# A change to a kernel

A Trainium2 kernel in raw Bass. Each change is traced through the code before it is run; then its result is given, and at the end why.

## The inputs

From the reference program:

~~~python
kernel_name = 'mk_conv_attn_hybrid_d2_conv_nchw128_bec5f7'
~~~

The reference program's inputs, by name, type and shape:

~~~text
x: float32 [32, 128, 32, 32]
L0_conv_weight: float32 [128, 128, 3, 3]
L0_conv_bias: float32 [128]
L1_attn_rx_theta: float32 [8]
L1_attn_ry_theta: float32 [8]
L1_attn_w_comb: float32 [128, 128]
L1_attn_b_comb: float32 [128]
L1_attn_w1: float32 [512, 8]
L1_attn_b1: float32 [512]
L1_attn_w2: float32 [128, 512]
L1_attn_b2: float32 [128]
L1_attn_g1: float32 [128]
L1_attn_beta1: float32 [128]
L1_attn_g2: float32 [128]
L1_attn_beta2: float32 [128]
L1_ffn_router_w: float32 [128, 8]
L1_ffn_router_b: float32 [8]
L1_ffn_expert_w: float32 [8, 128, 128]
L1_ffn_expert_b: float32 [8, 128]
~~~

## The kernel

This version passes the check below. Parts that the changes do not touch are left out, as marked.

~~~python
import math
from contextlib import ExitStack
import numpy as np
import concourse.bass as bass
from concourse import mybir
F32 = mybir.dt.float32
F16 = mybir.dt.float16
BF16 = mybir.dt.bfloat16
I32 = mybir.dt.int32
ALU = mybir.AluOpType
ACT = mybir.ActivationFunctionType
AX = mybir.AxisListType
IMAGES, C, SIDE, TOKENS = 32, 128, 32, 1024
PADDED = SIDE + 2
GROUP_CHANNELS = 4
BLOCKS = TOKENS // 128
HALF = TOKENS // 2
HEADS, D = 16, 8
QUADS = HEADS // 4
FEATURES, HIDDEN, CHUNKS = 8, 512, 4
# ... lines 21 to 27 left out
SPLIT = 1024.0
SCORE_SCALE = 1.0 / (math.sqrt(D) * SPLIT * SPLIT)
DATA_SCALE = 512.0
WEIGHT_SCALE = 2.0 ** 14
TINY = 1e-30
EXPONENT_BITS = 0x7F800000
PAIR_PRODUCTS = ((0, 0), (0, 1), (1, 0))
ROUND = 1.5 * 2.0 ** 23
TURN_HI = 6.28125
TURN_LO = 2.0 * math.pi - 6.28125
HALF_SINE = (0.7071067781556869, -0.029462767169504807, 0.00036827228376790403,
             -2.1886103953064436e-06, 7.195782692868076e-09)
EPS = 1e-5
# ... lines 41 to 84 stand in the diff
        return tuple(OFFSET)
    return tuple(stage for stage, ahead in OFFSET.items() if 0 <= step + ahead < IMAGES)
def before(step, count):
    if isinstance(step, int):
        return sum(count(stages_of(s)) for s in range(FIRST, step))
    each = count(tuple(OFFSET))
    return step * each + (before(STEADY_FIRST, count) - STEADY_FIRST * each)
def conv_hybrid(nc, x, conv_w, conv_b, group_mean, identity, theta, ry, w_comb, b_comb, w1, b1, w2, b2,
                g1, beta1, g2, beta2, router_w, router_b, expert_w, expert_b, earlier, out):
    ctx = ExitStack()
    with ctx:
        def sb(name, shape, dtype=F32):
            return ctx.enter_context(nc.sbuf_tensor(name, shape, dtype))
# ... lines 98 to 110 left out
        bias_hidden = sb("bias_hidden", [128, CHUNKS])
        w_project = sb("w_project", [128, CHUNKS, C])
# ... lines 113 to 130 left out
        image = sb("image", [C, TOKENS])
# ... lines 132 to 137 left out
        tokens = [sb(f"tokens_of{n}", [128, BLOCKS, C]) for n in range(UNROLL)]
        normed = [sb(f"normed_of{n}", [128, BLOCKS, C]) for n in range(UNROLL)]
# ... lines 140 to 144 left out
        key_rows, query_rows = ([nc.dram_tensor(f"{name}_rows{n}", (2 * 128, TOKENS), F16, kind="Internal").ap()
                                 for n in range(2)] for name in ("key", "query"))
        keys = sb("keys", [128, QUADS, TOKENS], F16)
# ... lines 148 to 154 left out
        context = sb("context", [128, BLOCKS, C])
# ... lines 156 to 167 left out
        hidden = sb("hidden", [128, CHUNKS, HALF])
        gated = hidden[:].rearrange("p (n j) t -> p n j t", n=2)
# ... lines 170 to 175 left out
        x2 = sb("x2", [128, BLOCKS, C])
        normed3, normed3_t = context, context_t
# ... lines 178 to 191 left out
        mixed = x2
# ... lines 193 to 199 left out
        bank = ctx.enter_context(nc.psum_tensor("bank", [128, HALF], F32))
# ... lines 201 to 206 left out
        job_ready = sem("job_ready")
        job_taken = sem("job_taken")
# ... lines 209 to 212 left out
        keys_moved = [sem(f"keys{n}_moved") for n in range(2)]
# ... lines 214 to 224 left out
        normed2_ready, x2_ready = sem("normed2_ready"), sem("x2_ready")
        feature_ready = sem("feature_ready")
        normed3_ready, normed3_split = sem("normed3_ready"), sem("normed3_split")
# ... lines 228 to 233 left out
        loads = [(raw_conv, conv_w), (bias_conv, conv_b.rearrange("c one -> one c").broadcast_to([128, C])),
                 (mean_of_group, group_mean), (ident, identity),
                 (shift, theta), (ry_angle[:, 0, :], ry), (w_combine, w_comb), (bias_combine, b_comb),
                 (w_hidden_rest[:, 0, :], w1), (bias_hidden, b1), (w_project, w2), (bias_project, b2), (gain1, g1),
                 (offset1, beta1), (gain2, g2), (offset2, beta2), (w_router, router_w),
                 (bias_router, router_b), (raw_expert, expert_w), (bias_expert, expert_b),
                 (is_earlier, earlier)]
        FILLS = 10
        MOVES = 4
        def everywhere(row):
            return row[:, :].unsqueeze(1).broadcast_to([128, BLOCKS // 2, row.shape[1]])
        def blocks_of(half):
            return slice(4 * half, 4 * half + 4)
# ... lines 247 to 253 stand in the diff
                engine.wait_ge(semaphore, value)
        def steps(engine, body):
            for step in range(FIRST, STEADY_FIRST):
                body(step, step % UNROLL)
            with engine.Fori(STEADY_FIRST, STEADY_END - UNROLL + 1, UNROLL) as first:
                for n in range(UNROLL):
                    body(first + n, (STEADY_FIRST + n) % UNROLL)
            for step in range(STEADY_END, LAST + 1):
                body(step, step % UNROLL)
        block = ctx.enter_context(nc.Block())
        @block.sync
        def _(sp):
            for tile, source in loads:
                sp.dma_start(tile if isinstance(tile, bass.AP) else tile[:], source).then_inc(weights_loaded, 16)
            sp.wait_ge(w_hidden_split, 1)
            for pairing in range(PARTS * PARTS):
                sp.dma_start(w_hidden[FEATURES * pairing:FEATURES * (pairing + 1), :],
                             w_hidden_part[:, pairing % PARTS, :]).then_inc(w_hidden_stacked, 16)
            def spill_keys(which):
                for n in range(2):
                    sp.dma_start(key_rows[which].rearrange("(h n s) t -> n h s t", n=2, s=2 * D)[n],
                                 turned[:, which, :]).then_inc(spill_done[which], 16)
                    sp.dma_start(query_rows[which].rearrange("(h n d) t -> n h d t", n=2, d=D)[n],
                                 turned[:, which, :]).then_inc(spill_done[which], 16)
            def move_keys(which):
                for q in range(2):
                    quad = 2 * which + q
                    for tile, rows_of in ((keys, key_rows[which]), (queries, query_rows[which])):
                        sp.dma_start(tile[:, quad, :],
                                     rows_of.rearrange("(n q s) t -> q n s t", q=2, s=STRIP)[q]) \
                            .then_inc(keys_moved[which], 16)
            def step_program(step, phase):
                stages = stages_of(step)
                jobs, base, where = job_counter(step)
                if "tail" in stages:
                    sp.wait_ge(job_taken, base + where["image", 1, 0] + 1)
                    sp.dma_start(out[step + OFFSET["tail"], :, :], image_out[:]).then_inc(image_stored, 16)
                if "attend" in stages:
                    if "tail" not in stages:
                        wait(sp, scores_ready, step * PAIRS)
                    sp.wait_ge(spill_done[1], 16 * MOVES * step + 16 * MOVES)
# ... lines 295 to 301 stand in the diff
                    for which in range(2):
                        sp.wait_ge(job_taken, base + where["key", which, 0] + 1)
                        spill_keys(which)
                    sp.wait_ge(spill_done[0], 16 * MOVES * at + 16 * MOVES)
                    move_keys(0)
            steps(sp, step_program)
            sp.wait_ge(image_stored, 16 * IMAGES)
        @block.tensor
        def _(pe):
            pe.wait_ge(weights_loaded, 16 * len(loads))
            pe.wait_ge(filled, FILLS)
            pe.wait_ge(w_hidden_stacked, 16 * PARTS * PARTS)
            pe.wait_ge(peaks_ready, 1)
# ... lines 315 to 322 left out
            def score_group(image_at, phase, group):
                quad, half, blk = where_is(group)
# ... lines 325 to 327 left out
                for head in range(4):
                    rows = slice(STRIP * head, STRIP * (head + 1))
                    pair = 2 * phase + 2 * group + head // 2
                    last = nc.tensor.matmul(scores[pair % 3][:, head % 2 * HALF:(head % 2 + 1) * HALF],
                                            keys[rows, quad, 128 * blk:128 * (blk + 1)],
                                            queries[rows, quad, half * HALF:(half + 1) * HALF],
# ... lines 334 to 336 left out
            def sum_group(image_at, phase, group, scored):
                quad, half, blk = where_is(group)
                unit = group // 16
                if group % 32 == 0:
                    pe.wait_ge(values_ready[group // 32], image_at + 1)
                if group % 16 == 0:
                    wait(pe, sums_saved, image_at * QUADS + unit)
                if not scored:
                    pe.wait_ge(probs_ready, image_at * PAIRS + (2 * group + 2))
                for head in range(4):
                    pair = 2 * phase + 2 * group + head // 2
                    last = nc.tensor.matmul(sums_acc[STRIP * head:STRIP * (head + 1), :],
                                            values[:, blk, 8 * (quad // 2) + 2 * head + quad % 2, :],
                                            probs[:, pair % RING, head % 2 * HALF:(head % 2 + 1) * HALF],
                                            start=(group % 16 == 0), stop=(group % 16 == 15))
                if group % 16 == 15:
                    last.then_inc(sums_ready, 1)
# ... lines 354 to 360 stand in the diff
                    last = nc.tensor.matmul(to[:, 0:1], mean_of_group[:], channel_stats[:, 0:1], start=True, stop=True)
                elif kind == "spread":
                    pe.wait_ge(deviation_ready, at + 1)
                    last = nc.tensor.matmul(to[:, 0:1], mean_of_group[:], group_stats[:, 2:3], start=True, stop=True)
# ... lines 365 to 371 stand in the diff
                                                padded[:, of_data, row:row + SIDE // 2, tap % 3:tap % 3 + SIDE],
                                                start=(n == 0), stop=(n == 26))
                elif kind in ("tokens", "turn_context", "turn_tokens", "image"):
                    if kind == "turn_tokens":
                        pe.wait_ge(normed3_ready, 2 * at + i + 1)
                    elif kind == "image":
                        pe.wait_ge(mixed_ready, BLOCKS * at + 4 * i + 4)
                    source = {"turn_context": context, "turn_tokens": normed3, "image": mixed}
                    for n in range(4):
                        blk = 4 * i + n
                        piece = layer0[:, 128 * blk:128 * (blk + 1)] if kind == "tokens" else source[kind][:, blk, :]
                        last = nc.tensor.transpose(to[:, 128 * n:128 * (n + 1)], piece, ident[:])
                elif kind == "key":
# ... lines 385 to 390 left out
                elif kind == "context":
# ... lines 392 to 397 left out
                elif kind == "combine":
# ... lines 399 to 402 left out
                elif kind == "features":
# ... lines 404 to 408 left out
                elif kind == "turn_gates":
                    pe.wait_ge(gates_ready, at + 1)
                    last = nc.tensor.transpose(to[:, 0:128], gates_wide[:].rearrange("p z a e -> p (z a e)"), ident[:])
                elif kind == "hidden":
                    last = nc.tensor.matmul(to[:, :], w_hidden[:, 128 * j:128 * (j + 1)],
                                            feature_t[:, i * HALF:(i + 1) * HALF], start=True, stop=True)
                elif kind == "project":
                    for m in range(PROJECT_PARTS[j], PROJECT_PARTS[j + 1]):
                        n, chunk = m // CHUNKS, m % CHUNKS
                        last = nc.tensor.matmul(to[:, 128 * n:128 * (n + 1)], hidden[:, chunk, 128 * n:128 * (n + 1)],
                                                w_project[:, chunk, :],
                                                start=(chunk == 0), stop=(chunk == CHUNKS - 1))
                elif kind == "route":
                    for blk in range(BLOCKS):
                        last = nc.tensor.matmul(to[:, EXPERTS * blk:EXPERTS * (blk + 1)],
                                                normed3_t[:, 128 * blk:128 * (blk + 1)],
                                                w_router[:], start=True, stop=True)
                elif kind == "expert_bias":
                    last = nc.tensor.matmul(to[:, :], gates_t[:],
                                            bias_expert[:, 4 * i:4 * i + 4, :].rearrange("p a c -> p (a c)"),
                                            start=True, stop=True)
                elif kind == "expert":
                    if i % 4 == 0 and j == 0:
                        pe.wait_ge(normed3_split, 2 * at + (i // 4 + 1))
                    for of_data, of_weight in PAIR_PRODUCTS:
# ... lines 434 to 440 stand in the diff
                jobs, base, where = job_counter(step)
                for group in range(GROUPS):
                    scored = False
                    if group + 2 < GROUPS:
                        if "attend" in stages:
                            score_group(step, phase, group + 2)
                            scored = True
# ... lines 448 to 460 stand in the diff
        def _(act):
            GATE_GROUP = 42
            def step_program(step, phase):
                stages = stages_of(step)
                for pair in range(PAIRS):
                    if pair == 2 * GATE_GROUP and "finish" in stages:
                        act.wait_ge(below_ready, step + OFFSET["finish"] + 1)
                        nc.scalar.activation(weight[:], below[:], ACT.Exp).then_inc(weight_ready, 1)
                    if "attend" in stages:
                        act.wait_ge(scores_ready, step * PAIRS + (pair + 1))
                        at = 2 * phase + pair
                        nc.scalar.activation(probs[:, at % RING, :], scores[at % 3][:, :], ACT.Exp,
                                             scale=SCORE_SCALE).then_inc(probs_ready, 1)
            steps(act, step_program)
        @block.gpsimd
        def _(pool):
# ... lines 477 to 487 left out
            def layer_rstd(layer, at, half):
                blocks = blocks_of(half)
                pool.wait_ge(stats_ready[layer], 2 * at + (half + 1))
# ... lines 491 to 494 left out
            def scale_x1(at, half):
                part = normed1[:, blocks_of(half), :]
                pool.wait_ge(normed1_ready, 2 * at + (half + 1))
                nc.gpsimd.tensor_tensor(part, part, everywhere(gain1), ALU.mult).then_inc(x1_scaled, 1)
                pool.wait_ge(x1_scaled, 2 * at + (half + 1))
                nc.gpsimd.tensor_tensor(x1_bias[:, blocks_of(half), :], part, everywhere(offset1_bias),
                                        ALU.add).then_inc(x1_bias_ready, 1)
            def add_x2(at, phase, half):
                part = normed2[:, blocks_of(half), :]
                pool.wait_ge(normed2_ready, 2 * at + (half + 1))
                link(nc.gpsimd.tensor_tensor(part, part, everywhere(gain2), ALU.mult))
                nc.gpsimd.tensor_tensor(x2[:, blocks_of(half), :], part, tokens[phase][:, blocks_of(half), :],
                                        ALU.add).then_inc(x2_ready, 1)
            def mix(base, where, blk):
                pool.wait_ge(job_taken, base + (where["expert", blk, 1] + 1))
# ... lines 510 to 514 left out
                                        ALU.add).then_inc(mixed_ready, 1)
            def make_angle(at, phase, half):
                blocks = blocks_of(half)
                pool.wait_ge(normed_ready, 2 * at + (half + 1))
                nc.gpsimd.tensor_tensor(angle[:, blocks, :], normed[phase][:, blocks, :], everywhere(shift),
                                        ALU.add).then_inc(angle_ready, 1)
            def bias_residuals(at, phase, half):
                blocks = blocks_of(half)
                pool.wait_ge(angle_ready, 2 * at + (half + 1))
                nc.gpsimd.tensor_tensor(normed[phase][:, blocks, :], normed[phase][:, blocks, :],
                                        everywhere(bias_combine), ALU.add).then_inc(normed_biased, 1)
                link(nc.gpsimd.tensor_tensor(tokens[phase][:, blocks, :], tokens[phase][:, blocks, :],
                                             everywhere(offset2), ALU.add))
            def step_program(step, phase):
# ... lines 529 to 541 stand in the diff
                    layer_rstd(3, finish, 0)
                    add_x2(finish, finish_phase, 1)
                    layer_rstd(3, finish, 1)
                if "pre" in stages:
                    pool.wait_ge(job_taken, base + (where["spread", 0, 0] + 1))
                    link(nc.gpsimd.tensor_tensor(group_rstd[:, 0:1], group_stats[:, 3:4], eps[:, 0:1], ALU.add))
                    nc.gpsimd.tensor_tensor(group_rstd[:, 1:2], group_rstd[:, 0:1], minus_half[:, 0:1],
                                            ALU.pow).then_inc(group_rstd_ready, 1)
                if "conv" in stages:
                    layer_rstd(0, conv, 0)
                    layer_rstd(0, conv, 1)
                    make_angle(conv, conv_phase, 0)
                    make_angle(conv, conv_phase, 1)
                if "finish" in stages:
# ... lines 556 to 564 stand in the diff
                    layer_rstd(1, step, 0)
                if "finish" in stages:
                    mix(base, where, 4)
                if "attend" in stages:
                    scale_x1(step, 0)
                if "finish" in stages:
                    mix(base, where, 5)
                    mix(base, where, 6)
                pool.sem_clear(pool_step)
            steps(pool, step_program)
        @block.vector
        def _(dve):
            done = [0]
# ... lines 578 to 595 left out
            def split(whole, parts, rest):
                link(nc.vector.tensor_copy(parts[0], whole))
                link(nc.vector.tensor_tensor(rest, whole, parts[0], ALU.subtract))
                link(nc.vector.tensor_copy(parts[1], rest))
                link(nc.vector.tensor_tensor(rest, rest, parts[1], ALU.subtract))
                return nc.vector.tensor_copy(parts[2], rest)
# ... lines 602 to 617 left out
            for n, raw in enumerate((raw_conv, raw_expert)):
# ... lines 619 to 633 left out
            for n, (raw, parts) in enumerate(((raw_conv, w_conv[:].rearrange("p v t c -> p v (t c)")),
                                              (raw_expert, w_expert[:]))):
                link(nc.vector.tensor_scalar(parts[:, 0, :], raw, weight_scale[:, n:n + 1], None, ALU.mult))
                nc.vector.scalar_tensor_tensor(parts[:, 1, :], raw, weight_scale[:, n:n + 1], parts[:, 0, :],
# ... lines 638 to 641 left out
            def channel_moments(at):
                dve.wait_ge(image_loaded, 16 * at + 16)
                nc.vector.bn_stats(pixel_stats[:, 0, :], image[:, 0:HALF])
                link(nc.vector.bn_stats(pixel_stats[:, 1, :], image[:, HALF:TOKENS]))
                nc.vector.bn_aggr(channel_stats[:], pixel_stats[:].rearrange("p a s -> p (a s)")).then_inc(moments_ready, 1)
            def normalise_image(at, part):
                by_row = layer0[:].rearrange("p (r c) -> p r c", c=SIDE)
                high, low = (padded[:, n, 1:SIDE + 1, 1:SIDE + 1] for n in range(2))
                if part == 0:
                    dve.wait_ge(group_rstd_ready, at + 1)
                    link(nc.vector.tensor_scalar(layer0[:], image[:], group_stats[:, 0:1], group_rstd[:, 1:2],
                                                 ALU.subtract, ALU.mult))
                elif part == 1:
                    link(nc.vector.tensor_scalar(high, by_row, DATA_SCALE, None, ALU.mult))
                else:
                    nc.vector.scalar_tensor_tensor(low, by_row, DATA_SCALE, high, ALU.mult,
                                                   ALU.subtract).then_inc(padded_ready, 1)
            def token_moments(layer, source, blocks, ends_half):
                for blk in blocks:
                    last = nc.vector.bn_stats(block_stats[:, layer, blk, :], source[:, blk, :])
                link(last)
                for blk in blocks:
                    last = nc.vector.bn_aggr(token_stats[:, layer, blk, :], block_stats[:, layer, blk, :])
                if ends_half:
                    last.then_inc(stats_ready[layer], 1)
            def normalise(layer, at, half, source, target):
                dve.wait_ge(rstd_ready[layer], 2 * at + (half + 1))
                for blk in range(4 * half, 4 * half + 4):
                    last = nc.vector.tensor_scalar(target[:, blk, :], source[:, blk, :], token_stats[:, layer, blk, 0:1],
                                                   rstd[:, layer, blk:blk + 1], ALU.subtract, ALU.mult)
                return last
# ... lines 673 to 689 left out
            def cosine_part(part, at):
                w, square, to = angle, turns, cosine
                if part == 0:
                    dve.wait_ge(angle_ready, 2 * at + 2)
                    link(nc.vector.tensor_scalar(turns, w, 1.0 / (2.0 * math.pi), ROUND, ALU.mult, ALU.add))
                elif part == 1:
                    link(nc.vector.tensor_scalar(turns, turns, ROUND, None, ALU.subtract))
                elif part == 2:
                    link(nc.vector.scalar_tensor_tensor(w, turns, -TURN_HI, w, ALU.mult, ALU.add))
                elif part == 3:
                    link(nc.vector.scalar_tensor_tensor(w, turns, -TURN_LO, w, ALU.mult, ALU.add))
                elif part == 4:
                    link(nc.vector.tensor_tensor(square, w, w, ALU.mult))
                elif part == 5:
                    link(nc.vector.tensor_scalar(to, square, HALF_SINE[4], None, ALU.mult))
                elif part < 9:
                    link(nc.vector.scalar_tensor_tensor(to, to, HALF_SINE[9 - part], square, ALU.add, ALU.mult))
                elif part == 9:
                    link(nc.vector.scalar_tensor_tensor(w, to, HALF_SINE[0], w, ALU.add, ALU.mult))
                elif part == 10:
                    link(nc.vector.tensor_tensor(square, w, w, ALU.mult))
                else:
                    link(nc.vector.tensor_scalar(to, square, -1.0, 1.0, ALU.mult, ALU.add))
            def cosine_products(first, end):
                by_head = scratch[:, 2, :].rearrange("p (h d) -> p h d", d=D)
                cos = [by_head[:, :, d] for d in range(D)]
                for d in range(first, end):
                    if d == 1:
                        nc.vector.tensor_tensor(product[:, :, 0], cos[1], cos[2], ALU.mult)
                        link(nc.vector.tensor_tensor(product[:, :, 1], cos[0], cos[1], ALU.mult))
                    else:
                        if d + 1 < D:
                            nc.vector.tensor_tensor(product[:, :, 0], product[:, :, 0], cos[d + 1], ALU.mult)
                        link(nc.vector.tensor_tensor(product[:, :, d], product[:, :, d - 1], cos[d], ALU.mult))
            def split_products(part):
                if part == 0:
# ... lines 726 to 739 left out
            def rank_experts(part):
                other, own = (logits[:].unsqueeze(2).broadcast_to(all_pairs),
                              logits[:].unsqueeze(3).broadcast_to(all_pairs))
                if part == 0:
                    link(nc.vector.tensor_reduce(top[:], logits[:], axis=AX.X, op=ALU.max))
                    nc.vector.tensor_tensor(below[:], logits[:], top[:].unsqueeze(2).broadcast_to(gate_shape),
                                            ALU.subtract).then_inc(below_ready, 1)
                    link(nc.vector.tensor_tensor(tied[:], other, own, ALU.is_equal))
                elif part == 1:
                    nc.vector.tensor_tensor(ahead_of[:], other, own, ALU.is_gt)
                    link(nc.vector.tensor_tensor(tied[:], tied[:], is_earlier[:].unsqueeze(1).broadcast_to(all_pairs),
                                                 ALU.mult))
                else:
                    link(nc.vector.tensor_tensor(ahead_of[:], ahead_of[:], tied[:], ALU.add))
                    link(nc.vector.tensor_reduce(rank[:], ahead_of[:], axis=AX.X, op=ALU.add))
            def weigh_experts(at):
                dve.wait_ge(weight_ready, at + 1)
                link(nc.vector.scalar_tensor_tensor(chosen[:], rank[:], float(CHOSEN), weight[:], ALU.is_lt, ALU.mult))
                link(nc.vector.tensor_reduce(chosen_sum[:], chosen[:], axis=AX.X, op=ALU.add))
                link(nc.vector.reciprocal(chosen_inv[:], chosen_sum[:]))
                nc.vector.tensor_tensor(gates, chosen[:], chosen_inv[:].unsqueeze(2).broadcast_to(gate_shape),
                                        ALU.mult).then_inc(gates_ready, 1)
# ... lines 762 to 764 left out
            def split_normed3(half):
                columns = slice(half * HALF, (half + 1) * HALF)
                high, low = (normed3_halves[:, n, columns] for n in range(2))
                link(nc.vector.tensor_scalar(high, normed3_t[:, columns], DATA_SCALE, None, ALU.mult))
                nc.vector.scalar_tensor_tensor(low, normed3_t[:, columns], DATA_SCALE, high, ALU.mult,
                                               ALU.subtract).then_inc(normed3_split, 1)
            def save_sums(at, unit):
                which, half = unit // 2, unit % 2
                dve.wait_ge(sums_ready, QUADS * at + (unit + 1))
                nc.vector.tensor_copy(sums[:, which, half * HALF:(half + 1) * HALF],
                                      sums_acc[:, :]).then_inc(sums_saved, 1)
            def take(step, phase, base, stage, kind, i, j, number):
                at = step + OFFSET[stage]
                kept = (phase + OFFSET[stage]) % UNROLL
# ... lines 779 to 782 left out
                def taken(instruction):
                    instruction.then_inc(job_taken, 1)
                def before_that(semaphore, value):
                    wait(dve, semaphore, value)
                if kind == "key":
                    before_that(spill_done[i], 16 * MOVES * at)
                elif kind == "image" and i == 0:
                    before_that(image_stored, 16 * at)
                elif kind == "combine" and i == 0:
                    before_that(normed_biased, 2 * at + 2)
                elif kind == "project":
                    before_that(x1_bias_ready, 2 * at + (i + 1))
                elif kind == "expert" and j == 0:
                    before_that(mixed_ready, BLOCKS * at + (i - 1))
                dve.wait_ge(job_ready, base + (number + 1))
                if kind == "mean":
                    taken(nc.vector.tensor_copy(group_stats[:, 0:1], frm[:, 0:1]))
                    dve.wait_ge(job_taken, base + (number + 1))
# ... lines 801 to 804 left out
                elif kind == "spread":
                    taken(nc.vector.tensor_copy(group_stats[:, 3:4], frm[:, 0:1]))
                elif kind == "conv":
                    taken(nc.vector.scalar_tensor_tensor(layer0[:, columns], frm[:, :], unscale[:, 0:1],
                                                         image[:, columns], ALU.mult, ALU.add))
                elif kind == "tokens":
                    taken(nc.vector.tensor_tensor(tokens[kept][:, blocks, :], by_token, everywhere(bias_conv), ALU.add))
                elif kind == "key":
                    taken(nc.vector.tensor_copy(turned[:, i, :], frm[:, :].bitcast(F16)))
                elif kind == "context":
# ... lines 815 to 818 left out
                    taken(nc.vector.tensor_tensor(
                        context[:, 2 * i:2 * i + 2, :].rearrange("p a (h q d) -> p (a h) q d", q=2, d=D),
                        by_pair[:, :, 0:2 * (D + 1)].rearrange("p h (q e) -> p h q e", q=2)[:, :, :, 0:D],
                        inverse.unsqueeze(3).broadcast_to([128, 16, 2, D]), ALU.mult))
                elif kind == "turn_context":
                    taken(nc.vector.tensor_copy(context_t[:, columns], frm[:, :]))
                elif kind == "combine":
                    taken(nc.vector.tensor_tensor(attended[:, blocks, :], by_token, normed[kept][:, blocks, :], ALU.add))
                elif kind == "features":
                    taken(nc.vector.tensor_copy(feature_t[:], frm[0:STACK, :].bitcast(BF16)))
                elif kind == "hidden":
                    taken(nc.vector.tensor_scalar(hidden[:, j, :], frm[:, :], bias_hidden[:, j:j + 1], 0.0,
                                                  ALU.add, ALU.max))
                elif kind == "project":
                    taken(nc.vector.tensor_tensor(projected[:, blocks, :], by_token, x1_bias[:, blocks, :], ALU.add))
                elif kind == "turn_tokens":
                    taken(nc.vector.tensor_copy(normed3_t[:, columns], frm[:, :]))
                elif kind == "route":
# ... lines 837 to 839 left out
                elif kind == "turn_gates":
                    taken(nc.vector.tensor_copy(gates_t[:], frm[0:BLOCKS * EXPERTS, 0:128]))
                elif kind == "expert_bias":
                    taken(nc.vector.tensor_tensor(mixed[:, blocks, :], by_token, x2[:, blocks, :], ALU.add))
                elif kind == "expert":
                    taken(nc.vector.tensor_tensor(
                        gated[:, i % 2, j, :].rearrange("p (a c) -> p a c", a=4), by_token,
                        gates_unscaled[:, i, 4 * j:4 * j + 4].unsqueeze(2).broadcast_to([128, 4, C]), ALU.mult))
                elif kind == "image":
                    taken(nc.vector.tensor_copy(image_out[:, columns], frm[:, :]))
            def step_program(step, phase):
                stages = stages_of(step)
                jobs, base, where = job_counter(step)
                done[0] = 0
                pre, conv, keyed, finish = (step + OFFSET[stage] for stage in ("pre", "conv", "keys", "finish"))
                kept = (phase + OFFSET["conv"]) % UNROLL
# ... lines 856 to 864 stand in the diff
                        if group == 56:
                            made("combine", 0, 1)
                            token_moments(1, attended, range(0, 4), True)
                        if group == 58:
                            normalise(1, step, 0, attended, normed1).then_inc(normed1_ready, 1)
                    if "finish" in stages:
                        if group == 6:
                            made("combine", 1, 1)
                            token_moments(1, attended, range(4, 8), True)
                        if group == 8:
                            normalise(1, finish, 1, attended, normed1).then_inc(normed1_ready, 1)
                        if group == 10:
                            feature_cosines(finish)
                        if group == 11:
                            stack_features()
                        if group == 20:
                            made("project", 0, 2)
                            token_moments(2, projected, range(0, 2), False)
                        if group == 21:
# ... lines 884 to 961 stand in the diff
def kernel(x, L0_conv_weight, L0_conv_bias, L1_attn_rx_theta, L1_attn_ry_theta, L1_attn_w_comb, L1_attn_b_comb,
           L1_attn_w1, L1_attn_b1, L1_attn_w2, L1_attn_b2, L1_attn_g1, L1_attn_beta1, L1_attn_g2, L1_attn_beta2,
           L1_ffn_router_w, L1_ffn_router_b, L1_ffn_expert_w, L1_ffn_expert_b):
    import concourse.bacc as bacc
    from concourse.bass_utils import run_bass_kernel_spmd
    def rows(row, times=1):
        return np.tile(np.asarray(row)[None, :], (128, times))
    bias_blocks = np.zeros((BLOCKS, EXPERTS, BLOCKS, C), np.float32)
    for blk in range(BLOCKS):
        bias_blocks[blk, :, blk, :] = np.asarray(L1_ffn_expert_b)
    laid_out = {
        "x": np.asarray(x).reshape(IMAGES, C, TOKENS),
        "conv_w": np.asarray(L0_conv_weight).transpose(1, 2, 3, 0).reshape(C, 9 * C),
# ... lines 975 to 983 left out
        "b1": np.asarray(L1_attn_b1).reshape(CHUNKS, 128).T,
        "w2": np.asarray(L1_attn_w2).reshape(C, CHUNKS, 128).transpose(2, 1, 0),
# ... lines 986 to 994 left out
        "earlier": np.tile(np.tril(np.ones((EXPERTS, EXPERTS), np.float32), -1)[None], (128, 1, 1)),
# ... lines 996 to 998 left out
    for name, array in laid_out.items():
        array = np.ascontiguousarray(array)
        arrays[f"in_{name}"] = array
        args.append(nc.dram_tensor(f"in_{name}", array.shape, mybir.dt.from_np(array.dtype), kind="ExternalInput").ap())
# ... lines 1003 to 1006 left out
~~~

## The check

Each version is built for the chip and then run in the instruction-level simulator with its race detector on. The run must end, and the outputs must be finite and agree with the reference within bounds. A version can fail by a data race, a semaphore race, a deadlock, NaN or inf, wrong values, a read of memory that it has not written, or a refusal by the build. The simulator fills memory that was never written with NaN and refuses most reads of bytes that still belong to an earlier tile.

## Change 1, to the kernel above

~~~diff
--- before.py
+++ after.py
@@ -41,44 +41,44 @@
 FIRST, LAST = -3, IMAGES + 1
 OFFSET = {"pre": 3, "conv": 2, "keys": 1, "attend": 0, "finish": -1, "tail": -2}
 STEADY_FIRST, STEADY_END, UNROLL = 2, IMAGES - 3, 3
-MID, END = 0, 1
 def schedule():
-    jobs = [(0, END, "tail", "expert", 7, 1)]
-    jobs += [(1 + n, END, "finish", "context", 2 + n, 0) for n in range(2)]
-    jobs += [(3, END, "finish", "turn_context", 1, 0)]
-    jobs += [(4 + n, END, "finish", "combine", 1, n) for n in range(2)]
-    jobs += [(6 + n, END, "conv", "conv", 0, n) for n in range(5)]
-    jobs += [(11, END, "tail", "image", 1, 0)]
-    jobs += [(12, END, "finish", "features", 0, 0)]
-    jobs += [(13 + 7 * i + j, END, "finish", "hidden", i, j) for i in range(2) for j in range(CHUNKS)]
-    jobs += [(17 + 7 * i + n, END, "finish", "project", i, n) for i in range(2) for n in range(3)]
-    jobs += [(27 + n, END, "conv", "conv", 1, n) for n in range(5)]
-    jobs += [(32 + 3 * i, END, "finish", "turn_tokens", i, 0) for i in range(2)]
-    jobs += [(33 + i, END, "conv", "tokens", i, 0) for i in range(2)]
-    jobs += [(36, END, "finish", "route", 0, 0)]
-    jobs += [(37 + i, END, "keys", "key", i, 0) for i in range(2)]
-    jobs += [(39, MID, "pre", "mean", 0, 0), (40, MID, "pre", "spread", 0, 0)]
-    jobs += [(40, END, "finish", "turn_gates", 0, 0)]
-    jobs += [(41 + i, END, "finish", "expert_bias", i, 0) for i in range(2)]
-    jobs += [(at, END, "finish", "expert", n // 2, n % 2)
-             for n, at in enumerate((43, 44, 45, 46, 47, 48, 49, 53, 57, 58, 59, 60, 61, 62, 63))]
-    jobs += [(50 + n, END, "attend", "context", n, 0) for n in range(2)]
-    jobs += [(52, END, "attend", "turn_context", 0, 0)]
-    jobs += [(54 + n, END, "attend", "combine", 0, n) for n in range(2)]
-    jobs += [(56, END, "finish", "image", 0, 0)]
-    return sorted(jobs, key=lambda job: job[0:2])
+    jobs = [(0, "tail", "expert", 7, 1)]
+    jobs += [(1 + n, "finish", "context", 2 + n, 0) for n in range(2)]
+    jobs += [(3, "finish", "turn_context", 1, 0)]
+    jobs += [(4 + n, "finish", "combine", 1, n) for n in range(2)]
+    jobs += [(6 + n, "conv", "conv", 0, n) for n in range(5)]
+    jobs += [(11, "tail", "image", 1, 0)]
+    jobs += [(12, "finish", "features", 0, 0)]
+    jobs += [(13 + 7 * i + j, "finish", "hidden", i, j) for i in range(2) for j in range(CHUNKS)]
+    jobs += [(17 + 7 * i + n, "finish", "project", i, n) for i in range(2) for n in range(3)]
+    jobs += [(27 + n, "conv", "conv", 1, n) for n in range(4)]
+    jobs += [(31 + 3 * i, "finish", "turn_tokens", i, 0) for i in range(2)]
+    jobs += [(32 + i, "conv", "tokens", i, 0) for i in range(2)]
+    jobs += [(35, "finish", "route", 0, 0)]
+    jobs += [(36 + i, "keys", "key", i, 0) for i in range(2)]
+    jobs += [(38, "pre", "mean", 0, 0), (39, "pre", "spread", 0, 0)]
+    jobs += [(40, "finish", "turn_gates", 0, 0)]
+    jobs += [(41 + i, "finish", "expert_bias", i, 0) for i in range(2)]
+    jobs += [(at, "finish", "expert", n // 2, n % 2)
+             for n, at in enumerate((43, 44, 45, 46, 47, 48, 49, 53, 56, 57, 58, 60, 61, 62, 63))]
+    jobs += [(50 + n, "attend", "context", n, 0) for n in range(2)]
+    jobs += [(52, "attend", "turn_context", 0, 0)]
+    jobs += [(54 + n, "attend", "combine", 0, n) for n in range(2)]
+    jobs += [(59, "finish", "image", 0, 0)]
+    return sorted(jobs, key=lambda job: job[0])
 JOBS = schedule()
-LAST_PART = {"conv": 4, "combine": 1, "project": 2}
-CONV_PARTS = (0, 5, 10, 15, 21, 27)
+IN_PARTS = ("conv", "combine", "project")
+CONV_PARTS = ((0, 5, 10, 15, 21, 27), (0, 7, 14, 21, 27))
 PROJECT_PARTS = (0, 5, 10, 16)
-def is_whole(kind, j):
-    return j == LAST_PART.get(kind, j)
+def is_whole(kind, i, j):
+    parts = {"conv": len(CONV_PARTS[i % 2]) - 1, "combine": 2, "project": len(PROJECT_PARTS) - 1}
+    return j == parts.get(kind, j + 1) - 1
 def numbered(stages):
     out, number = [], 0
-    for group, position, stage, kind, i, j in JOBS:
+    for group, stage, kind, i, j in JOBS:
         if stage in stages:
-            out.append((group, position, stage, kind, i, j, number))
-            number += is_whole(kind, j)
+            out.append((group, stage, kind, i, j, number))
+            number += is_whole(kind, i, j)
     return out, number
 def stages_of(step):
     if not isinstance(step, int):
@@ -247,7 +247,7 @@
         def job_counter(step):
             jobs, _ = numbered(stages_of(step))
             base = before(step, lambda stages: numbered(stages)[1])
-            where = {(kind, i, j): number for _, _, _, kind, i, j, number in jobs}
+            where = {(kind, i, j): number for _, _, kind, i, j, number in jobs}
             return jobs, base, where
         def wait(engine, semaphore, value):
             if not isinstance(value, int) or value > 0:
@@ -295,7 +295,7 @@
                     move_keys(1)
                 if "pre" in stages:
                     if "conv" in stages:
-                        sp.wait_ge(job_taken, base + where["conv", 1, LAST_PART["conv"]] + 1)
+                        sp.wait_ge(job_taken, base + where["conv", 1, 3] + 1)
                     sp.dma_start(image[:], x[step + OFFSET["pre"], :, :]).then_inc(image_loaded, 16)
                 if "keys" in stages:
                     at = step + OFFSET["keys"]
@@ -354,7 +354,7 @@
             def job(step, base, where, stage, kind, i, j, number):
                 at = step + OFFSET[stage]
                 to = bank
-                if kind not in LAST_PART or j == 0:
+                if j == 0 or kind not in IN_PARTS:
                     wait(pe, job_taken, base + number)
                 if kind == "mean":
                     pe.wait_ge(moments_ready, at + 1)
@@ -365,7 +365,7 @@
                 elif kind == "conv":
                     if j == 0:
                         pe.wait_ge(padded_ready, at + 1)
-                    for n in range(CONV_PARTS[j], CONV_PARTS[j + 1]):
+                    for n in range(CONV_PARTS[i][j], CONV_PARTS[i][j + 1]):
                         tap, (of_weight, of_data) = n // 3, PAIR_PRODUCTS[n % 3]
                         row = i * SIDE // 2 + tap // 3
                         last = nc.tensor.matmul(to[:, :], w_conv[:, of_weight, tap, :],
@@ -434,7 +434,7 @@
                         last = nc.tensor.matmul(to[:, :], normed3_halves[:, of_data, 128 * i:128 * (i + 1)],
                                                 w_expert[:, of_weight, j * HALF:(j + 1) * HALF],
                                                 start=(of_data + of_weight == 0), stop=(of_data == 1))
-                if is_whole(kind, j):
+                if is_whole(kind, i, j):
                     last.then_inc(job_ready, 1)
             def step_program(step, phase):
                 stages = stages_of(step)
@@ -448,13 +448,10 @@
                     elif "keys" in stages:
                         score_group(step + 1, (phase + 1) % UNROLL, group + 2 - GROUPS)
                         scored = True
-                    for at, position, stage, kind, i, j, number in jobs:
-                        if at == group and position == MID:
-                            job(step, base, where, stage, kind, i, j, number)
                     if "attend" in stages:
                         sum_group(step, phase, group, scored)
-                    for at, position, stage, kind, i, j, number in jobs:
-                        if at == group and position == END:
+                    for at, stage, kind, i, j, number in jobs:
+                        if at == group:
                             job(step, base, where, stage, kind, i, j, number)
             steps(pe, step_program)
         @block.scalar
@@ -529,13 +526,18 @@
                 stages = stages_of(step)
                 jobs, base, where = job_counter(step)
                 done[0] = 0
-                finish, conv = step + OFFSET["finish"], step + OFFSET["conv"]
-                finish_phase, conv_phase = (phase + OFFSET["finish"]) % UNROLL, (phase + OFFSET["conv"]) % UNROLL
+                finish, keyed, conv = (step + OFFSET[stage] for stage in ("finish", "keys", "conv"))
+                finish_phase, keyed_phase, conv_phase = ((phase + OFFSET[stage]) % UNROLL
+                                                         for stage in ("finish", "keys", "conv"))
                 if "tail" in stages:
                     mix(base, where, 7)
                 if "finish" in stages:
                     layer_rstd(1, finish, 1)
                     scale_x1(finish, 1)
+                if "keys" in stages:
+                    bias_residuals(keyed, keyed_phase, 0)
+                    bias_residuals(keyed, keyed_phase, 1)
+                if "finish" in stages:
                     layer_rstd(2, finish, 0)
                     add_x2(finish, finish_phase, 0)
                     layer_rstd(2, finish, 1)
@@ -556,9 +558,6 @@
                     mix(base, where, 0)
                     mix(base, where, 1)
                     mix(base, where, 2)
-                if "conv" in stages:
-                    bias_residuals(conv, conv_phase, 0)
-                    bias_residuals(conv, conv_phase, 1)
                 if "finish" in stages:
                     mix(base, where, 3)
                 if "attend" in stages:
@@ -856,9 +855,6 @@
                 def made(*which):
                     dve.wait_ge(job_taken, base + (where[which] + 1))
                 for group in range(GROUPS):
-                    for at, position, stage, kind, i, j, number in jobs:
-                        if at == group and position == MID:
-                            take(step, phase, base, stage, kind, i, j, number)
                     if "attend" in stages:
                         if group == 1:
                             place_values(1, step, 0)
@@ -884,78 +880,77 @@
                             token_moments(2, projected, range(2, 4), True)
                         if group == 24:
                             normalise(2, finish, 0, projected, normed2).then_inc(normed2_ready, 1)
+                        if group == 26:
+                            dve.wait_ge(x2_ready, 2 * finish + 1)
+                            token_moments(3, x2, range(0, 4), True)
                         if group == 27:
                             made("project", 1, 2)
                             token_moments(2, projected, range(4, 8), True)
+                            normalise(3, finish, 0, x2, normed3).then_inc(normed3_ready, 1)
                         if group == 28:
-                            dve.wait_ge(x2_ready, 2 * finish + 1)
-                            token_moments(3, x2, range(0, 4), True)
-                        if group == 29:
                             normalise(2, finish, 1, projected, normed2).then_inc(normed2_ready, 1)
                         if group == 30:
-                            normalise(3, finish, 0, x2, normed3).then_inc(normed3_ready, 1)
-                        if group == 32:
                             dve.wait_ge(x2_ready, 2 * finish + 2)
                             token_moments(3, x2, range(4, 8), True)
+                        if group == 32:
+                            normalise(3, finish, 1, x2, normed3).then_inc(normed3_ready, 1)
                         if group == 34:
-                            normalise(3, finish, 1, x2, normed3).then_inc(normed3_ready, 1)
-                        if group == 35:
                             made("turn_tokens", 0, 0)
                             split_normed3(0)
-                        if group == 37:
+                        if group == 35:
+                            made("turn_tokens", 1, 0)
+                            split_normed3(1)
+                        if group == 36:
                             made("route", 0, 0)
                             rank_experts(0)
+                        if group == 37:
+                            rank_experts(1)
                         if group == 38:
-                            rank_experts(1)
+                            rank_experts(2)
                         if group == 39:
-                            rank_experts(2)
+                            weigh_experts(finish)
                         if group == 40:
-                            weigh_experts(finish)
-                        if group == 41:
                             unscale_gates(finish)
-                            split_normed3(1)
                     if "keys" in stages:
-                        if group in (13, 14):
-                            cosine_part(group - 5, keyed)
+                        if group == 5:
+                            cosine_part(9, keyed)
+                        if group == 7:
+                            cosine_part(10, keyed)
+                        if group == 9:
+                            cosine_part(11, keyed)
+                        if 12 <= group < 15:
+                            cosine_products(group - 11, group - 10)
                         if group == 16:
-                            cosine_part(10, keyed)
+                            cosine_products(4, 5)
                         if group == 17:
-                            cosine_part(11, keyed)
-                            cosine_products(1, 2)
+                            cosine_products(5, 7)
                         if group == 18:
-                            cosine_products(2, 4)
-                        if group == 19:
-                            cosine_products(4, 5)
-                        if group in (22, 23):
-                            cosine_products(group - 17, group - 16)
-                        if group == 25:
                             cosine_products(7, 8)
                             split_products(0)
-                        if group == 26:
+                        if group == 19:
                             split_products(1)
                         if group == 33:
                             place_values(0, step, 2)
                     if "pre" in stages:
-                        if group == 36:
+                        if group == 35:
                             channel_moments(pre)
-                        if 44 <= group < 47:
-                            normalise_image(pre, group - 44)
                     if "conv" in stages:
+                        if 2 <= group < 5:
+                            normalise_image(conv, group - 2)
                         if group in (41, 42):
                             half = group - 41
                             made("tokens", half, 0)
                             token_moments(0, tokens[kept], range(4 * half, 4 * half + 4), True)
-                        if group in (43, 45):
-                            half = (group - 43) // 2
+                        if group in (43, 44):
+                            half = group - 43
                             normalise(0, conv, half, tokens[kept], normed[kept]).then_inc(normed_ready, 1)
-                        if 49 <= group < 56:
-                            cosine_part(group - 49, conv)
-                        if group == 57:
-                            cosine_part(7, conv)
+                        for part, at in enumerate((46, 47, 48, 50, 53, 55, 57, 59, 61)):
+                            if group == at:
+                                cosine_part(part, conv)
                     if "attend" in stages and group % 16 == 15:
                         save_sums(step, group // 16)
-                    for at, position, stage, kind, i, j, number in jobs:
-                        if at == group and position == END and is_whole(kind, j):
+                    for at, stage, kind, i, j, number in jobs:
+                        if at == group and is_whole(kind, i, j):
                             take(step, phase, base, stage, kind, i, j, number)
                 dve.sem_clear(vector_step)
             steps(dve, step_program)
~~~

### Trace

1. Hunks in order.
   - `schedule()` drops MID/END. `conv` i=1 goes to 4 parts (27-30), turn_tokens to 31/34, tokens 32/33, route 35, key 36/37, mean 38, spread 39, image 0 to 59, and late experts move. `CONV_PARTS` and `is_whole` now depend on i.
   - `job_counter` unpacks 6-tuples.
   - The SP image load waits on `where["conv", 1, 3]`.
   - PE: bank wait, conv part range, `is_whole`, one job loop per group.
   - Pool: `bias_residuals` moves from conv to the start of the next step under "keys" (tokens, normed).
   - DVE: the MID loop goes; layer-3 statistics, gate work, cosines, products and `split_normed3` move; `normalise_image` moves from "pre" groups 44-46 to "conv" groups 2-4.

2. Part counts. `CONV_PARTS[0]` has 6 bounds, so 5 parts (groups 6-10). `CONV_PARTS[1]` has 5 bounds, so 4 parts (27-30), the last with j=3, which matches the SP key. Both cover n=0..26, with start at 0 and stop at 26. For other kinds `parts.get(kind, j + 1) - 1` equals j, so they are whole; combine ends at j=1, project at j=2. With expert i=7, `i % 2` keeps the eager `CONV_PARTS` index legal.

3. Can a job land inside a multi-part result in `bank`? By group: combine 4-5, conv 6-10, project 17-19 and 24-26, conv 27-30, combine 54-55. No other job carries these groups, and every group has at most one job. Parts with j>0 skip the `job_taken` wait, but nothing else writes the bank between them. Numbers agree on PE and DVE because both walk the same list.

4. `normalise_image(conv, ...)`. In step s, pre is image s+3; in step s+1, conv is the same image. First trip: step -3 loads image 0, takes moments at 35, mean at 38, spread at 39, and Pool raises `group_rstd_ready` to 1. Step -2 waits for `at + 1` = 1 at group 2. Could the next load overwrite `image` first? In step -2 SP waits for `job_taken` of conv (1,3), which follows the normalise and both reads of `image` by the conv takes. Group_stats column 0 is rewritten only by the mean at 38, later on DVE. Group_rstd is rewritten after spread 39.

5. `layer0` and `padded` at groups 2-4. PE last read `layer0` for tokens (groups 32, 33 of the previous step) and `padded` for conv (group 30). DVE waited on `job_ready` for each, so those reads are complete. The new conv at group 6 waits `padded_ready >= at + 1`, raised once per image at group 4. Both lifetimes shrink.

6. `bias_residuals(keyed)`. It waits `angle_ready >= 2*at + half + 1`, met by `make_angle` one step earlier. `keyed_phase` is (phase+1)%3, the slot that image had as conv phase (phase-1+1+2... taken at the earlier step: ((phase-1)+2)%3), equal. Concurrent DVE writes go to (phase+2)%3. Combine i=0 for that image comes a step later and waits `normed_biased >= 2*at + 2`. Its tokens are read by Pool's own `add_x2` two steps later, after a `link`.

7. Tokens slot reuse. conv and finish share slot (phase+2)%3. The takes at 32 and 33 write the halves of tokens that `add_x2(finish, 0)` and `add_x2(finish, 1)` must have read. DVE group 30 waits `x2_ready >= 2*finish + 2`, before 32. That wait closes it.

8. Layer-3 cycle question. Pool order: rstd(2,0), add_x2(0), rstd(2,1), rstd(3,0), add_x2(1), rstd(3,1). DVE 24 gives normed2 half 0; 26 waits x2 half 0 and raises stats 3. At 27 `token_moments(2, 4..8)` raises stats 2 half 1 before `normalise(3, 0)` waits; Pool then does rstd(2,1) and rstd(3,0). DVE 28 feeds add_x2(1), 30 raises stats 3 half 1, 32 normalises. PE turn_tokens 1 at 34 follows. `normed3` is `context`: its earlier reader, turn_context 1, was taken at 3, and its next writer is group 50. No cycle.

9. Gates. Route is taken at 35, `below_ready` at 36, and `weigh_experts` at 39 waits for `weight_ready`. ACT makes it after pair 83, that is group 41's scores, which PE issues at iteration 39 before the spread job. PE can reach 39: mean at 38 needs the key 1 take at 37 and moments from 35, and DVE takes mean before its own 39. `sum_group(39)` has no `sums_saved` wait. No deadlock with GATE_GROUP still 42.

10. `unscale_gates` at 40 now precedes the turn_gates take, which formerly proved that `gates` had been written. Does it wait itself? Its body is left out; it receives `finish`, consistent with a wait on `gates_ready`, but that cannot be confirmed. The Trainium skill says a DVE read after write without a semaphore is unsafe, so this is the least closed place. Its result is read at 43, after turn_gates and expert_bias takes chained through PE.

11. `split_normed3(1)` at 35 calls `made("turn_tokens", 1, 0)`, taken at 34. The halves' last PE readers are experts up to group 0, long taken. Expert 0 at 43 waits `normed3_split`.

12. Cosine order: parts 0-8 at 46..61, 9-11 at 5, 7, 9 next step, products 1-7 at 12, 13, 14, 16, 17 (two), 18. Every part appears once, in order, each linked. Part 0 waits both angle halves; Pool makes them after groups 43 and 44 and before any mix. Across `feature_cosines` at 10 only `cosine` stays live; before the change `angle`, `turns` and `cosine` all did. Aliases of `product` and its parts are left out; the products run at 12 instead of 17, a second unseen point. Keys at 36/37 read parts split at 18/19. The keys rows for quads 0 and 1 were last scored before group 32.

13. Late experts: (4,0) at 56 needs 3 mixes, (5,0) at 58 needs 4, (6,0) at 61 needs 5, (7,0) at 63 needs 6. Pool's `mix(3)` follows expert (3,1) at 53; rstd(1,step,0) has stats from 56; `mix(4)` follows 57; scale_x1 follows 58; `mix(5)` follows 60. Image 0 at 59 waits 4 mixes. All are available in time.

14. Steady loop: steps 2..28, 27 trips in threes, all stages present. At the tail, step 33 has only tail jobs, with the last image's mix 7 and image 1; no new key is looked up there.

15. Forecast: no printed line fails. The riskiest new access is the tokens write at 32, closed by the `x2_ready` wait at 30. Residual risk is the unseen `unscale_gates` wait and the unseen `product` aliases, either of which would appear as a data race. A pass is expected.

Verdict before the run: it passes the check (chance of passing: 84 in 100).

### Result

The version passed the check. It also gave the right result on a Trainium2 chip.

## Why change 1 passed

A near version failed with a data race:

~~~text
PsumBankConflict: PSUM bank conflict (core 0): PE WRITE(bank) and the earlier DVE READ(bank) both use PSUM bank 7, partitions 0-31, and nothing orders them: the earlier instruction is DVE instruction #311 and engine PE is only synchronized with DVE instructions through #308.
[cut]
~~~

From that version to this one:

~~~diff
--- before.py
+++ after.py
@@ -68,4 +68,5 @@
     return sorted(jobs, key=lambda job: job[0])
 JOBS = schedule()
+IN_PARTS = ("conv", "combine", "project")
 CONV_PARTS = ((0, 5, 10, 15, 21, 27), (0, 7, 14, 21, 27))
 PROJECT_PARTS = (0, 5, 10, 16)
@@ -354,5 +355,5 @@
                 at = step + OFFSET[stage]
                 to = bank
-                if j == 0 or kind == "expert":
+                if j == 0 or kind not in IN_PARTS:
                     wait(pe, job_taken, base + number)
                 if kind == "mean":
~~~

PE sends every job's output through one PSUM tensor, `bank`, which DVE empties before raising `job_taken`. The easiest place to break it is PE's wait before reusing the bank, rewritten here as `if j == 0 or kind not in IN_PARTS: wait(pe, job_taken, base + number)`. Only "conv", "combine" and "project" build one result over several j, so only they may skip the wait when j > 0. A "hidden" job also has j from 0 to 3, yet each is whole: `is_whole` is true for it, and DVE reads the bank and writes `hidden[:, j, :]` each time. Since "hidden" is not in `IN_PARTS`, PE waits for every one.

The near version tested `j == 0 or kind == "expert"`. Of the kinds with j > 0 that are whole, that leaves only "hidden" unguarded at j = 1, 2, 3. Its run reported `PE WRITE(bank)` against an earlier `DVE READ(bank)`, with PE synchronized only through #308 and the read at #311. The two versions differ only for "hidden" with j > 0, so the write is one of those matmuls; the read is most likely DVE's take of the job before it.

The deciding rule is the message's: two engines on one bank need an order. The Trainium skill's PSUM page agrees, since two engines on the same bank and quadrant collide.

The trace in hindsight. The forecast was right, but the trace never reached the closest risk. Step 3 came nearest: it lists the split kinds and says "Parts with j>0 skip the `job_taken` wait", without asking which other kinds have j > 0. "hidden" and "expert" do, and `kind not in IN_PARTS` makes both wait. Step 15 named the tokens write instead.

Step 12 is false in "before any mix": with "tail" present, Pool runs `mix(base, where, 7)` first in `step_program`, ahead of `make_angle`; only the mixes of the "finish" image follow it. Step 14's "27 trips in threes" miscounts: steps 2 to 28 are 27 steps, which the loop covers in nine trips of three.

The pass settles, for the simulator, the doubts of steps 10 and 12 over `unscale_gates` and the `product` aliases, both resting on left-out lines; the chip result was also right.

To carry over. When the condition that lets PE skip its wait on a shared PSUM bank is rewritten, list every job kind whose j exceeds 0 and check that only kinds building one result over several j skip it.
